# A change to a kernel

A Trainium2 kernel in raw Bass. Each change is traced through the code before it is run; then its result is given, and at the end why.

## The inputs

From the reference program:

~~~python
kernel_name = 'mk_decoder_postln_d2_seqx_r8_69ca25'
~~~

The reference program's inputs, by name, type and shape:

~~~text
x: float32 [4, 256, 256]
ctx_512: float32 [4, 256, 64]
L0_attn_w_q: float32 [256, 2048]
L0_attn_b_q: float32 [2048]
L0_attn_w_k: float32 [256, 2048]
L0_attn_b_k: float32 [2048]
L0_attn_w_v: float32 [256, 2048]
L0_attn_b_v: float32 [2048]
L0_attn_w_o: float32 [2048, 256]
L0_attn_b_o: float32 [256]
L0_xattn_Wq: float32 [64, 64]
L0_xattn_Wk: float32 [64, 64]
L0_xattn_gamma_raw: float32 []
L0_ffn_weight: float32 [256, 256]
L0_ffn_scale: float32 [256]
L0_ffn_expert_masks: float32 [32, 256, 256]
L0_ffn_router_w: float32 [32, 256]
L1_attn_Wq: float32 [256, 2048]
L1_attn_Wk: float32 [256, 512]
L1_attn_Wv: float32 [256, 512]
L1_attn_Wo: float32 [2048, 256]
L1_attn_head_scale: float32 [1, 16, 1, 1]
L1_xattn_W_k: float32 [64, 64]
L1_xattn_b_k: float32 [64]
L1_xattn_ln_gamma: float32 [256]
L1_xattn_ln_beta: float32 [256]
L1_ffn_w_router: float32 [256, 16]
L1_ffn_we1: float32 [16, 256, 128]
L1_ffn_we3: float32 [16, 256, 128]
L1_ffn_we2: float32 [16, 128, 256]
L1_ffn_ws1: float32 [256, 512]
L1_ffn_ws3: float32 [256, 512]
L1_ffn_ws2: float32 [512, 256]
~~~

## The kernel

This version passes the check below. Parts that the changes do not touch are left out, as marked.

~~~python
import concourse.bass as bass
from concourse import mybir
from contextlib import ExitStack
F32 = mybir.dt.float32
F32R = mybir.dt.float32r
BF16 = mybir.dt.bfloat16
ALU = mybir.AluOpType
ACT = mybir.ActivationFunctionType
AX = mybir.AxisListType
P = 128
B, T, D = 4, 256, 256
NT = B * T // P
# ... lines 13 to 15 left out
BANK = 512
# ... lines 17 to 19 left out
PASS_STEPS, STEPS = HEADS // 2, GROUP // 2
PAIRS_OF_HEADS = 2 * PASS_STEPS
SCALE = DH ** -0.5
DC = 64
EPS = 1e-5
EXPERTS0 = 32
# ... lines 26 to 29 left out
HALF_TILES = (range(0, NT // 2), range(NT // 2, NT))
# ... lines 31 to 62 left out
        sb = lambda name, shape, dt=F32: ctx.enter_context(nc.sbuf_tensor(name, shape, dt))
# ... lines 64 to 69 left out
        c.sim = sb("sim", [P, NT, T])
# ... lines 71 to 81 left out
        c.small = sb("small", [P, 2, KC * D])
# ... lines 83 to 93 left out
        c.raw = {n: sb(f"raw_{n}", [DH, GROUP, D] if n == "o" else [P, KC, GROUP * DH]) for n in "qkvo"}
        c.spare = sb("spare", [P, 4, 2 * BANK])
        c.masks = Masks(c)
        c.grouping = Grouping(c, sb)
# ... lines 98 to 108 left out
LOW = slice(DC, 2 * DC)
# ... lines 110 to 114 left out
def keep_warm(c, count, bank=3):
# ... lines 116 to 118 left out
class Beginning:
    def __init__(self, c):
        self.c, self.nc, self.a = c, c.nc, c.a
    def __enter__(self):
        c = self.c
        self.memory = ExitStack()
        sb = lambda name, shape, dt=F32: self.memory.enter_context(c.nc.sbuf_tensor(f"su_{name}", shape, dt))
# ... lines 126 to 132 left out
        S = lambda name: c.sem(f"su_{name}")
        self.s_x = [S(f"x{h}") for h in range(2)]
# ... lines 135 to 169 left out
    def load_x(self, sp, h):
        sp.dma_start(self.c.x[:, 4 * h:4 * h + 4], self.a["x"][2 * h:2 * h + 2].rearrange("b (t p) d -> p (b t) d", p=P)).then_inc(self.s_x[h], 16)
    def turn_x(self, pe, h):
        c = self.c
        pe.wait_ge(self.s_x[h], 16)
# ... lines 175 to 245 left out
    def high(self, act):
# ... lines 247 to 254 left out
        small = c.banks[2][:, 0:3 * DC].rearrange("k (i n) -> k i n", i=3)
        nc.scalar.activation(self.wt[:, :, 0], small, ACT.Copy)
        nc.scalar.activation(self.wt[:, :, 1], small, ACT.Copy)
        nc.scalar.activation(c.rt[:, :, :, 0], again(c.banks[2][:, 256:256 + KC * EXPERTS0].rearrange("p (k e) -> p k e", k=KC), EXPERTS0), ACT.Copy).then_inc(self.s_small_hi, 1)
# ... lines 259 to 266 left out
        for b in range(B):
            act.wait_ge(self.s_scores, b + 1)
            src = c.banks[1 + b][:].rearrange("p (h n) -> p h n", h=2)
            nc.scalar.activation(c.sim[:, 2 * b:2 * b + 2], src, ACT.Copy, scale=1.0 / 16).then_inc(self.s_sim, 1)
# ... lines 271 to 276 left out
    def low_x(self, dve, h):
        for k in range(KC):
            dve.wait_ge(self.s_x_hi, KC * h + k + 1)
            self.nc.vector.tensor_tensor(self.c.xt_lo[:, k, self.half(h)], self.c.banks[3 + k][:], f32(self.c.xt_hi[:, k, self.half(h)]), ALU.subtract).then_inc(self.s_x_lo, 1)
# ... lines 281 to 294 left out
    def low_others(self, dve):
        c, nc = self.c, self.nc
        for h in range(2):
            dve.wait_ge(self.s_ctx_hi, h + 1)
            nc.vector.tensor_tensor(self.ctxt_lo[:, self.half(h)], c.banks[h][:], f32(self.ctxt_hi[:, self.half(h)]), ALU.subtract).then_inc(self.s_ctx_lo, 1)
        dve.wait_ge(self.s_small_hi, 1)
        small = c.banks[2][LOW, 0:3 * DC].rearrange("k (i n) -> k i n", i=3)
        nc.vector.tensor_tensor(self.wt[LOW, :, 0], small, f32(self.wt[LOW, :, 0]), ALU.subtract)
        nc.vector.tensor_tensor(self.wt[LOW, :, 1], small, f32(self.wt[LOW, :, 1]), ALU.subtract)
        nc.vector.tensor_tensor(c.rt[:, :, :, 1], again(c.banks[2][:, 256:256 + KC * EXPERTS0].rearrange("p (k e) -> p k e", k=KC), EXPERTS0),
                                f32(c.rt[:, :, :, 0]), ALU.subtract).then_inc(self.s_small_lo, 1)
        self.low_x(dve, 1)
    def low_products(self, dve):
# ... lines 308 to 317 left out
        for h in range(2):
            dve.wait_ge(self.s_rows, h + 1)
            nc.vector.tensor_tensor(c.kv[:, 4 * h:4 * h + 4], c.banks[4 - 4 * h][:].rearrange("p (t n) -> p t n", t=4),
                                    c.rows[:, ROW_BK, 0:P].unsqueeze(1).broadcast_to([P, 4, P]), ALU.add).then_inc(self.s_kv, 1)
    def gamma(self, dve):
# ... lines 323 to 329 left out
        nc.vector.tensor_scalar(c.quarter[:], c.gamma[:], 0.25, None, ALU.mult).then_inc(self.s_ready, 1)
# ... lines 331 to 336 left out
class AttentionWeights:
    def __init__(self, c, layer):
        self.c, self.layer, self.rope = c, layer, layer == 1
# ... lines 340 to 344 left out
    def __enter__(self):
        self.memory = ExitStack()
        sb = lambda name, shape, dt=F32: self.memory.enter_context(self.c.nc.sbuf_tensor(f"a{self.layer}_{name}", shape, dt))
        S = lambda name: self.c.sem(f"a{self.layer}_{name}")
        shape = {n: [P, KC, self.width[n]] for n in "qkv"} | {"o": [DH, GROUP, D]}
        self.raw = {n: self.c.raw[n][:] if n == "o" else self.c.raw[n][:, :, 0:self.width[n]] for n in "qkvo"}
# ... lines 351 to 370 left out
    def units(self, s):
        if self.rope:
            first, ahead = s % PASS_STEPS == 0, s % STEPS and (s + 1) % PASS_STEPS
# ... lines 374 to 378 left out
        if self.rope and n in "qk":
            return (self.s_raw_odd if g % 2 else self.s_raw)[n], (g // 2 + 1) * 16
        return self.s_raw[n], (g + 1) * 16
    def gather(self, pool, half):
        for i in range(STAGES):
            pool.wait_ge(self.s_stored[i], 16 * stored(i, half))
        for t in HALF_TILES[half]:
            place = self.c.grouping.place[:, t:t + 1]
            self.c.nc.gpsimd.indirect_dma_start(self.got[t], None, self.c.y_sorted[half], bass.IndirectOffsetOnAxis(place, 0)).then_inc(self.s_got[t], 16)
# ... lines 388 to 398 left out
    def root(self, pool, half):
# ... lines 400 to 403 left out
        nc.gpsimd.tensor_tensor(norm.rstd[:, part], norm.shifted[:, part], self.c.half_neg[:, part], ALU.pow).then_inc(norm.s_rstd, 1)
# ... lines 405 to 408 left out
    def first_loads(self, sp, which="kqvo"):
# ... lines 410 to 416 left out
    def split(self, pool, parts, done):
        nc = self.c.nc
        for hi, lo, raw in parts:
            n = self.own.inc(nc.gpsimd.tensor_tensor(hi, raw, self.c.one[:].unsqueeze(1).broadcast_to(list(raw.shape)), ALU.mult))
        pool.wait_ge(self.own.sem, n)
        for hi, lo, raw in parts:
            last = nc.gpsimd.tensor_tensor(lo, raw, f32(hi), ALU.subtract)
        last.then_inc(done, 1)
# ... lines 425 to 442 left out
    def second_splits(self, pool):
        self.split_all(pool, "v", 0, self.s_split_v)
class Masks:
    PAIRS, RAW = EXPERTS0 // 2, 2
    def __init__(self, c):
        self.c, self.nc = c, c.nc
# ... lines 449 to 458 stand in the diff
        if pair == 0:
            sp.wait_ge(self.s_spare, 1)
        elif pair >= self.RAW:
            sp.wait_ge(self.s_masked, pair - self.RAW + 1)
        for e in range(2):
            sp.dma_start(self.raw[pair % self.RAW][:, e], self.c.a["L0_ffn_expert_masks"][2 * pair + e].rearrange("(k p) i -> p k i", p=P)).then_inc(self.s_raw[pair % self.RAW], 16)
    def mask(self, pool, pair):
        pool.wait_ge(self.s_raw[pair % self.RAW], (pair // self.RAW + 1) * 32)
        wide = self.c.tern[:].unsqueeze(1).broadcast_to([P, 2, KC, D])
        self.nc.gpsimd.tensor_tensor(self.masked[pair], self.raw[pair % self.RAW], wide, ALU.mult).then_inc(self.s_masked, 1)
NORM_STEP, TURN_STEP = 4, 5
KEEP_STEP, KEPT_STEP, FIRST_NORM_STEP, X_STEP, FLAT_STEP, LOGITS_STEP, RANK_STEP = 6, 8, 9, 10, 11, 12, 13
# ... lines 471 to 485 left out
        if not rope and s in EARLY:
# ... lines 487 to 498 left out
def attention(c, layer, weights, beginning=None):
    nc, a = c.nc, c.a
    rope = layer == 1
    KH, units = weights.KH, weights.units
    s_raw, s_split_proj, s_split_v, s_split_o = weights.s_raw, weights.s_split_proj, weights.s_split_v, weights.s_split_o
    LAST = PAIRS_OF_HEADS - 1
# ... lines 505 to 521 left out
    with ExitStack() as ctx:
        sb = lambda name, shape, dt=F32: ctx.enter_context(nc.sbuf_tensor(f"a{layer}_{name}", shape, dt))
# ... lines 524 to 539 left out
        S = lambda name: c.sem(f"a{layer}_{name}")
# ... lines 541 to 548 left out
        if not rope:
            s_tanh, s_kept, s_kept_t, s_residual = S("tanh"), S("kept"), S("kept_t"), S("residual")
# ... lines 551 to 562 left out
        def _(sp):
# ... lines 564 to 570 left out
            for g in range(1, LAST_GROUP + 1):
# ... lines 572 to 586 left out
                if not rope and g == 1:
                    sp.dma_start(grouping.numbers[:], a["numbers"][:, 0:HALF_NT]).then_inc(grouping.s_numbers, 16)
# ... lines 589 to 592 left out
        def _(pool):
# ... lines 594 to 611 left out
            def ternary():
                pool.wait_ge(c.s_ffn_weight, 16)
                nc.gpsimd.tensor_scalar(c.clipped[:], c.ffn_weight[:], 2.0, 1.0, ALU.mult, ALU.min)
                pool.drain()
                nc.gpsimd.tensor_scalar(c.ffn_weight[:], c.clipped[:], -1.0, 12582912.0, ALU.max, ALU.add)
                pool.drain()
                nc.gpsimd.tensor_scalar(c.tern[:], c.ffn_weight[:], -12582912.0, None, ALU.add)
# ... lines 619 to 630 stand in the diff
            whole = c.one[:].broadcast_to([P, NTOK])
            values = c.kv[:].rearrange("p t n -> p (t n)")
            weighted = values
            def split_keys(part):
                if part == 0:
                    nc.gpsimd.tensor_tensor(c.kv_hi[:].rearrange("p t n -> p (t n)"), values, whole, ALU.mult)
                    nc.gpsimd.tensor_scalar(c.kvt_mean[:], c.kvt_sum[:], -1.0 / T, None, ALU.mult)
# ... lines 638 to 647 left out
                elif part == 3:
# ... lines 649 to 651 left out
                    nc.gpsimd.tensor_tensor(c.kvg_lo[:], weighted, f32(c.kvg_hi[:]), ALU.subtract).then_inc(c.masks.s_spare, 1)
# ... lines 653 to 660 left out
                weights.gather(pool, 1)
            for s in range(LAST + 1):
                if not rope and s % STEPS:
# ... lines 664 to 678 stand in the diff
                    split_o(s // STEPS)
                if s % STEPS == 0 and s < LAST - 1 and not rope:
                    split_v(s // STEPS + 1)
                if not rope and s == 0:
                    pool.wait_ge(c.s_rows, 4 * 16)
                    nc.gpsimd.tensor_tensor(c.x[:], c.x[:], c.rows[:, ROW_BO].unsqueeze(1).broadcast_to([P, NT, D]), ALU.add).then_inc(s_residual, 1)
                if rope and s == NORM_STEP - 1:
                    weights.root(pool, 1)
                if not rope and s % STEPS and s // STEPS < 4:
                    split_keys(s // STEPS)
                if not rope:
# ... lines 690 to 695 stand in the diff
                n = number[step, s, u]
                if n >= RING:
                    pe.wait_ge(s_taken, n - RING + 1)
# ... lines 699 to 797 left out
            def last_output(heads):
                pe.wait_ge(s_split_o, LAST_GROUP + 1)
                pe.wait_ge(s_taken, taken("pv", LAST - 1 + (heads.stop - 1) // 2, (heads.stop - 1) % 2))
                for u in range(2):
                    pe.wait_ge(s_exp, LAST * NT + B + 2 * u)
# ... lines 803 to 818 left out
            def kept_transposes(half):
                pe.wait_ge(s_kept, half + 1)
                if half:
                    pe.wait_ge(s_taken, taken("pv", LAST, 1))
# ... lines 823 to 859 left out
            for s in range(LAST + 1):
# ... lines 861 to 869 left out
                first = 1 if rope and count else 2
# ... lines 871 to 978 left out
        def _(dve):
# ... lines 980 to 1005 left out
            def peaks(s):
                for i in range(3):
# ... lines 1008 to 1010 left out
                    mask = c.causal[:, 2 - width // P:].rearrange("p m k -> p (m k)")
# ... lines 1012 to 1020 left out
            def pv(s):
                for j in range(2):
# ... lines 1023 to 1029 left out
                    nc.vector.scalar_tensor_tensor(ot_lo[:, at], ring_bank("pv", s, j)[:], factor, f32(ot_hi[:, at]), op,
                                                   ALU.subtract).then_inc(s_taken, 1)
            def turn():
                for k in range(KC):
                    dve.wait_ge(weights.s_turn_hi, k + 1)
                    nc.vector.tensor_tensor(c.xt_lo[:, k, HALF:], ring_bank("turn", 0, k)[:], f32(c.xt_hi[:, k, HALF:]), ALU.subtract).then_inc(s_taken, 1)
# ... lines 1036 to 1041 left out
            def threshold(tile, begin, end):
                if rope or tile >= NT:
                    return
                if begin == 0:
                    nc.vector.tensor_copy(work[0][:], c.sim[:, tile])
                for op in range(begin, end):
# ... lines 1048 to 1050 left out
                        nc.vector.max(top8[:], work[r % 2][:])
                    elif r < ROUNDS - 1:
                        nc.vector.match_replace(work[1 - r % 2][:], top8[:], work[r % 2][:], -3e38)
# ... lines 1054 to 1060 stand in the diff
            def search(ops):
                for op in range(searched[0], searched[0] + ops):
                    threshold(SEARCHED[op // (2 * ROUNDS)], op % (2 * ROUNDS), op % (2 * ROUNDS) + 1)
                searched[0] += ops
            def middle(half):
                dve.wait_ge(s_tanh, half + 1)
                nc.vector.tensor_scalar(doubled[half], doubled[half], 1.0, c.quarter[:], ALU.add, ALU.mult)
            def keep(half, tiles):
# ... lines 1069 to 1072 left out
                if tiles.stop == HALF_TILES[half].stop:
                    last.then_inc(s_kept, 1)
            def symmetric(half):
                for u in range(B // 2):
                    b = 2 * half + u
                    dve.wait_ge(s_kept_t, b + 1)
                    rows = c.sim[:, 2 * b:2 * b + 2].rearrange("p t n -> p (t n)")
                    bank = c.banks[4 + b] if half else ring_bank("kept", 0, u)
                    last = nc.vector.tensor_tensor(rows, rows, bank[:], ALU.add)
# ... lines 1082 to 1098 stand in the diff
                    grouping.norm1.moments(dve, lambda t: c.x[:, t], 0)
                elif s == X_STEP:
                    for k in range(KC):
                        dve.wait_ge(s_early_hi, k + 1)
                        nc.vector.tensor_tensor(c.xt_lo[:, k, 0:HALF], ring_bank("turn", 0, k)[:], f32(c.xt_hi[:, k, 0:HALF]), ALU.subtract).then_inc(s_taken, 1)
                elif s == FLAT_STEP:
                    dve.wait_ge(grouping.s_flat, 1)
                    nc.vector.memset(grouping.total[:], 0.0).then_inc(s_taken, 1)
# ... lines 1107 to 1138 left out
            for s in range(LAST + 1):
# ... lines 1140 to 1152 left out
                if not late:
# ... lines 1154 to 1167 left out
                    if s < LAST - 1 and not (rope and count):
# ... lines 1169 to 1171 left out
                if late:
                    for u in range(1, count):
                        if u == 2:
                            inverses(s + 1)
# ... lines 1176 to 1181 stand in the diff
                    if not rope and s == 1:
                        dve.wait_ge(s_residual, 1)
                if s % STEPS and s < LAST:
# ... lines 1185 to 1189 left out
                            search(BETWEEN)
                        output(s // STEPS, u, ring_bank("o", s // STEPS, u))
                if rope and s % STEPS and s < NORM_STEP:
# ... lines 1193 to 1200 stand in the diff
                output(LAST_GROUP, u, c.banks[u])
class Norm:
    def __init__(self, c, name, sb, summed=False):
# ... lines 1204 to 1207 left out
        self.stats, self.mv = sb(f"{name}_stats", [P, NT, 6]), sb(f"{name}_mv", [P, NT, 2])
        self.shifted, self.rstd = sb(f"{name}_shifted", [P, NT]), sb(f"{name}_rstd", [P, NT])
# ... lines 1210 to 1219 left out
    def means(self, pool):
        for half in range(2):
            part = slice(HALF_TILES[half].start, HALF_TILES[half].stop)
            pool.wait_ge(self.s_sum, half + 1)
            self.nc.gpsimd.tensor_scalar(self.neg_mean[:, part], self.sums[:, part], -1.0 / D, None, ALU.mult).then_inc(self.s_mean, 1)
# ... lines 1225 to 1245 left out
    def apply(self, dve, half, s_done):
        self.wait(dve, half)
        for t in HALF_TILES[half]:
            x = self.c.x[:, t]
            mean, op = (self.neg_mean[:, t:t + 1], ALU.add) if self.summed else (self.mv[:, t, 0:1], ALU.subtract)
            self.nc.vector.tensor_scalar(x, x, mean, self.rstd[:, t:t + 1], op, ALU.mult).then_inc(s_done, 1)
class Transposed:
# ... lines 1253 to 1266 left out
    def dve(self, dve, halves=range(2)):
        for n, h, k in self.order(halves):
            dve.wait_ge(self.s_hi, self.base + n + 1)
            cols = slice(h * HALF, (h + 1) * HALF)
            self.nc.vector.tensor_tensor(self.c.xt_lo[:, k, cols], self.c.banks[4 + n][:], f32(self.c.xt_hi[:, k, cols]), ALU.subtract).then_inc(self.s_lo, 1)
    def wait(self, pe, half=1):
# ... lines 1273 to 1275 left out
class Router:
    def __init__(self, c, name, sb, w, experts, raw_banks, out, flat=None):
        self.c, self.nc, self.w, self.experts, self.raw_banks, self.out = c, c.nc, w, experts, raw_banks, out
        self.flat = flat if flat is not None else sb(f"{name}_flat", [2 * experts, NTOK])[:]
        self.s_raw, self.s_flat, self.s_logits = (c.sem(f"{name}_{n}") for n in ("raw", "flat", "logits"))
# ... lines 1281 to 1284 left out
        for half, bank in enumerate(self.raw_banks):
# ... lines 1286 to 1299 left out
    def act(self, act):
        for half, bank in enumerate(self.raw_banks):
            act.wait_ge(self.s_raw, half + 1)
            self.nc.scalar.activation(self.flat[:, half * HALF:(half + 1) * HALF], bank[0:2 * self.experts], ACT.Copy).then_inc(self.s_flat, 1)
SLOTS0 = 64
TILES0 = 39
CHUNK = BANK // SLOTS0
HALF_CHUNKS = -(-TILES0 // CHUNK)
CHUNKS = 2 * HALF_CHUNKS
HALF_NT = NT // 2
# ... lines 1310 to 1315 left out
class Grouping:
    def __init__(self, c, sb):
        self.c, self.nc = c, c.nc
        self.norm1, self.norm2 = (Norm(c, f"b_norm{i}", sb) for i in (1, 2))
        self.place, self.gain = sb("place", [P, NT], mybir.dt.uint32), sb("gain", [P, NT])
        self.numbers, self.chosen = sb("numbers", [P, HALF_NT, EXPERTS0]), sb("chosen", [P, HALF_NT + 1, EXPERTS0], BF16)
# ... lines 1322 to 1339 stand in the diff
        row = self.c.sim[0:1, HALF_NT * h:HALF_NT * h + 3].rearrange("p t n -> p (t n)").bitcast(BF16)
        return row[:, 0:TILES0 * EXPERTS0].rearrange("p (j e) -> p j e", e=EXPERTS0)
    def turn(self, pe, h, k, bank, done):
        pe.wait_ge(self.s_x, HALF_NT * (h + 1))
        for t in range(HALF_NT):
            last = self.nc.tensor.transpose(bank[:, t * P:(t + 1) * P], self.c.x[:, HALF_NT * h + t, k * P:(k + 1) * P], self.c.ident[:])
        last.then_inc(done, 1)
    def raw(self, pe, h, bank):
# ... lines 1348 to 1353 left out
    def logits(self, pe, h, bank):
# ... lines 1355 to 1359 left out
    def rank(self, pe, h, bank):
        pe.wait_ge(self.s_chosen, h + 1)
        out = bank[:, 0:(HALF_NT + 1) * EXPERTS0]
        self.nc.tensor.matmul(out, self.earlier[:], self.chosen[:].rearrange("p t e -> p (t e)"), start=True, stop=False)
        for t in range(HALF_NT):
            later = HALF_NT - t
            last = self.nc.tensor.matmul(out[:, (t + 1) * EXPERTS0:], self.every[:], self.chosen[:, t:t + 1].broadcast_to([P, later, EXPERTS0]),
                                         start=False, stop=t == HALF_NT - 1)
        last.then_inc(self.s_rank, 1)
    def flatten(self, act, h, bank):
# ... lines 1370 to 1378 stand in the diff
        for t in HALF_TILES[h]:
            where = bass.IndirectOffsetOnAxis(self.place[:, t:t + 1], 0)
            self.nc.gpsimd.indirect_dma_start(self.c.sorted_rows[h], where, self.c.x[:, t], None).then_inc(self.s_scattered[h], 16)
    def constants(self, dve):
        nc = self.nc
        nc.vector.memset(self.chosen[:, HALF_NT], 0.0)
        nc.vector.memset(self.every[:], 1.0)
        nc.vector.memset(self.ones[:], 1.0)
        nc.vector.memset(self.magic[:, 0:1], MAGIC)
        nc.vector.memset(self.magic[:, 1:2], -MAGIC)
        nc.vector.memset(self.tile_expert[:, TILES0:], 0.0)
        nc.vector.tensor_scalar(self.earlier[:], self.c.causal[:, 1], 0.0, None, ALU.is_lt)
        dve.wait_ge(self.s_numbers, 16)
        nc.vector.tensor_copy(self.tile_number[:, 0:EXPERTS0], self.numbers[0:1, 0])
        nc.vector.tensor_scalar(self.tile_number[:, EXPERTS0:], self.numbers[0:1, 0, 0:TILES0 + 1 - EXPERTS0], float(EXPERTS0), None, ALU.add)
        dve.drain()
        nc.vector.tensor_scalar(self.numbers[:], self.numbers[:], -float(EXPERTS0), None, ALU.add)
    def first_norm(self, dve, h, tiles):
        c = self.c
        self.norm1.wait(dve, h)
        for t in tiles:
            self.nc.vector.scalar_tensor_tensor(c.x[:, t], c.x[:, t], self.norm1.rstd[:, t:t + 1], c.sim[:, t], ALU.mult, ALU.add)
    def second_moments(self, dve, h):
        dve.drain()
        self.norm2.moments(dve, lambda t: self.c.x[:, t], h)
    def second_norm(self, dve, h, tiles):
        c, norm2 = self.c, self.norm2
        norm2.wait(dve, h)
        for t in tiles:
            self.nc.vector.scalar_tensor_tensor(c.x[:, t], c.x[:, t], norm2.mv[:, t, 0:1], norm2.rstd[:, t:t + 1].broadcast_to([P, D]), ALU.subtract, ALU.mult).then_inc(self.s_x, 1)
    def wide(self, v):
# ... lines 1410 to 1454 stand in the diff
        self.nc.vector.reciprocal(self.gain[:, HALF_NT * h:HALF_NT * (h + 1)], self.total[:])
    def compare(self, dve, h):
        nc = self.nc
        dve.drain()
        nc.vector.tensor_tensor(self.hits(h), self.through[0:1].unsqueeze(1).broadcast_to([1, TILES0, EXPERTS0]),
                                self.tile_number[:, 0:TILES0].unsqueeze(2).broadcast_to([1, TILES0, EXPERTS0]), ALU.is_le)
    def find(self, dve, h):
        nc = self.nc
        dve.drain()
        nc.vector.tensor_reduce(self.tile_expert[:, 0:TILES0], self.hits(h), AX.X, ALU.add)
        dve.drain()
        nc.vector.tensor_scalar(self.tile_expert[:, 0:TILES0], self.tile_expert[:, 0:TILES0], float(EXPERTS0 - 1), float(D), ALU.min, ALU.mult)
        dve.drain()
        nc.vector.tensor_copy(self.column[h][:], self.tile_expert[:]).then_inc(self.s_column, 1)
def graph_and_masked_experts(c, weights):
    nc, a = c.nc, c.a
    PAIRS = EXPERTS0 // 2
    YBANKS, YSTEPS, SIDE = 3, CHUNKS * CHUNK // 2, c.banks[3]
    grouping = c.grouping
    with ExitStack() as ctx:
        sb = lambda name, shape, dt=F32: ctx.enter_context(nc.sbuf_tensor(f"b_{name}", shape, dt))
# ... lines 1476 to 1480 left out
        masked, s_masked = c.masks.masked, c.masks.s_masked
        w = sb("w", [P, KC, EXPERTS0, D], F32R)
        w_flat = w[:].rearrange("p k e d -> p (k e d)")
        homes = [c.kvt[:], flat_of(c.kv[:])] + [c.spare[:, i] for i in range(4)]
# ... lines 1485 to 1488 left out
        S = lambda name: c.sem(f"b_{name}")
# ... lines 1490 to 1505 left out
        def _(sp):
            def store(r):
# ... lines 1508 to 1510 left out
                first = half * HALF_CHUNKS * CHUNK
                rows = slice((tiles.start - first) * SLOTS0, (tiles.stop - first) * SLOTS0)
                sp.dma_start(c.y_sorted[half][rows].rearrange("(u p) d -> p u d", p=SLOTS0),
                             staged[r % STAGES][:, 0:len(tiles) * D].rearrange("p (u d) -> p u d", d=D)).then_inc(s_stored[r % STAGES], 16)
            def load(q):
                if q in TAKEN_FROM:
# ... lines 1517 to 1525 stand in the diff
            sp.wait_ge(s_turned, 8)
            for q in range(2, HALF_CHUNKS):
                load(q)
            sp.wait_ge(s_turned, PAIRS)
# ... lines 1530 to 1532 left out
            sp.wait_ge(grouping.s_scattered[1], 16 * HALF_NT)
# ... lines 1534 to 1547 left out
        def _(pool):
            grouping.norm1.root(pool, 1, factor=c.less_sq[:])
            grouping.norm2.root(pool, 1)
# ... lines 1551 to 1558 stand in the diff
            def turn(pair):
                pe.wait_ge(s_masked, pair + 1)
                if pair >= 2:
                    pe.wait_ge(s_w, pair - 1)
                bank = c.banks[pair % 2][:].bitcast(BF16)
# ... lines 1564 to 1578 left out
            def products(q):
                pe.wait_ge(s_xt_lo, XT + KC * (q + 1))
                half, first_tile = q // HALF_CHUNKS, q % HALF_CHUNKS * CHUNK
# ... lines 1582 to 1589 stand in the diff
                    if j % 2 == 0 and m >= YBANKS:
                        pe.wait_ge(s_y, m - YBANKS + 1)
                    out = c.banks[m % YBANKS][0:SLOTS0, j % 2 * D:(j % 2 + 1) * D]
                    at = chunk_cols(q).start + j * SLOTS0
                    for k in range(KC):
                        moving = w_flat[:, bass.ds(columns[j] + k * EXPERTS0 * D, D)]
                        nc.tensor.matmul(out, c.xt_hi[:, k, at:at + SLOTS0], moving, start=k == 0, stop=False)
# ... lines 1597 to 1607 left out
            grouping.raw(pe, 1, SIDE)
            for pair in range(14, PAIRS):
                turn(pair)
            grouping.logits(pe, 1, SIDE)
            pe.wait_ge(grouping.s_column, 1)
            pe.wait_ge(s_w, PAIRS)
            turn_chunk(0)
# ... lines 1615 to 1620 stand in the diff
            turned3.wait(pe, 0)
        @block.scalar
        def _(act):
            def copied(pair):
                act.wait_ge(s_turned, pair + 1)
                nc.scalar.activation(w[:, :, 2 * pair:2 * pair + 2], c.banks[pair % 2][:].bitcast(BF16).rearrange("p (k e d) -> p k e d", k=KC, e=2), ACT.Copy).then_inc(s_w, 1)
            def high(q):
                if q >= 2:
                    act.wait_ge(s_out, CHUNK // 2 * (q - 1))
# ... lines 1630 to 1632 left out
            def evict(m):
# ... lines 1634 to 1638 left out
                nc.scalar.activation(staged[r % STAGES][:, part:part + width], c.banks[m % YBANKS][0:SLOTS0, 0:width], ACT.Copy).then_inc(s_y, 1)
# ... lines 1640 to 1659 left out
        def _(dve):
            def low(q):
                for k, bank in enumerate(chunk_banks(q)):
                    dve.wait_ge(s_xt_hi, XT + KC * q + k + 1)
# ... lines 1664 to 1673 stand in the diff
                nc.vector.tensor_tensor(c.xt_lo[:, k, HALF:], c.banks[6 + k][:], f32(c.xt_hi[:, k, HALF:]), ALU.subtract).then_inc(s_xt_lo, 1)
            grouping.choose(dve, 1, SIDE, s_done)
            low(0)
            low(1)
            grouping.put(dve, 1, SIDE, s_done)
# ... lines 1679 to 1690 left out
def cross_and_experts(c):
# ... lines 1692 to 1696 left out
    with ExitStack() as ctx:
        sb = lambda name, shape, dt=F32: ctx.enter_context(nc.sbuf_tensor(f"d_{name}", shape, dt))
# ... lines 1699 to 1706 left out
        logits = sb("logits", [P, NT, EXPERTS1])
        best, others, more = sb("best", [P, NT, 8]), sb("others", [P, NT, EXPERTS1]), sb("more", [P, NT, EXPERTS1])
        above, likely = sb("above", [P, NT, EXPERTS1]), sb("likely", [P, NT, EXPERTS1])
        total, weight = sb("total", [P, NT]), sb("weight", [P, NT])
        gate, primed = sb("gate", [P, NT, PIECES]), sb("primed", [P, 1])
        raw = [sb(f"raw{i}", [P, 3, D]) for i in range(2)]
# ... lines 1713 to 1715 left out
        S = lambda name: c.sem(f"d_{name}")
# ... lines 1717 to 1728 left out
        def _(sp):
            sp.wait_ge(c.s_added, c.added)
            sp.dma_start(wr[:], a["L1_ffn_w_router"].rearrange("(k p) e -> p k e", p=P)).then_inc(s_wr, 16)
            def load(j, done, first, third, second):
                sp.wait_ge(s_split_up, done)
                sp.dma_start(raw[j][:, 0].rearrange("p (k n) -> p k n", k=KC), first).then_inc(s_raw_up[j], 16)
                sp.dma_start(raw[j][:, 1].rearrange("p (k n) -> p k n", k=KC), third).then_inc(s_raw_up[j], 16)
                sp.wait_ge(s_split_down, done)
                sp.dma_start(raw[j][:, 2], second).then_inc(s_raw_down[j], 16)
# ... lines 1738 to 1750 left out
        def _(pool):
# ... lines 1752 to 1759 left out
            def split(j, part, done):
# ... lines 1761 to 1763 left out
                nc.gpsimd.tensor_tensor(w_lo[j][:, part], raw[j][:, part], f32(w_hi[j][:, part]), ALU.subtract).then_inc(done, 1)
# ... lines 1765 to 1772 left out
            def low(i, j):
                for half in range(2):
                    pool.wait_ge(s_h_hi, i * 4 + (2 * j + half + 1))
                    cols = slice(half * HALF, (half + 1) * HALF)
                    nc.gpsimd.tensor_tensor(h_lo[j][:, cols], act_full[j][:, cols], f32(h_hi[j][:, cols]), ALU.subtract).then_inc(s_h_lo, 1)
# ... lines 1778 to 1858 left out
        def _(act):
# ... lines 1860 to 1877 left out
            nc.scalar.activation(likely[:], above[:], ACT.Exp).then_inc(s_likely, 1)
# ... lines 1879 to 1892 left out
        def _(dve):
# ... lines 1894 to 1899 left out
            nc.vector.tensor_tensor(wr_split[:, :, :, 1], again(wr[:], EXPERTS1), f32(wr_split[:, :, :, 0]), ALU.subtract).then_inc(s_wr_lo, 1)
# ... lines 1901 to 1903 left out
            for h in range(2):
                dve.wait_ge(s_ot_hi, h + 1)
                cols = slice(h * HALF, (h + 1) * HALF)
                nc.vector.tensor_tensor(ot[LOW, cols], c.banks[h][LOW], f32(ot[LOW, cols]), ALU.subtract).then_inc(s_ot_lo, 1)
            for half in range(2):
# ... lines 1909 to 1917 left out
                nc.vector.tensor_scalar(peak[:, part], peak[:, part], -1.0, None, ALU.mult).then_inc(s_peak, 1)
            for half in range(2):
                part = slice(HALF_TILES[half].start, HALF_TILES[half].stop)
                dve.wait_ge(s_exp, HALF_TILES[half].stop)
# ... lines 1922 to 1930 left out
            wide = lambda v: v.broadcast_to([P, NT, EXPERTS1])
# ... lines 1932 to 1937 left out
            nc.vector.tensor_tensor(above[:], logits[:], wide(best[:, :, 0:1]), ALU.subtract).then_inc(s_above, 1)
# ... lines 1939 to 1957 left out
            flat = gate[:].rearrange("p t e -> p (t e)")
            def hidden(i, j):
                for half in range(2):
# ... lines 1961 to 1963 left out
                    nc.vector.tensor_tensor(act_full[j][:, cols], silu[:, half], c.banks[2 * half + 1][:], ALU.mult).then_inc(s_h, 1)
# ... lines 1965 to 1992 left out
def constants():
    import numpy as np
    freq = (1.0 / np.float32(10000.0) ** (np.arange(0, DH, 2, dtype=np.float32) / np.float32(DH))).astype(np.float32)
    angle = np.arange(T, dtype=np.float32)[None, :] * freq[:, None]
    cos, sin = np.cos(angle).astype(np.float32), np.sin(angle).astype(np.float32)
    return {
        "ident": np.eye(P, dtype=np.float32),
        "causal": np.triu(np.full((P, P), -1e30, np.float32), 1),
        "numbers": np.tile(np.arange(EXPERTS0, dtype=np.float32), (P, NT, 1)),
        "cos": np.concatenate([cos, cos]),
        "sin": np.concatenate([sin, -sin]),
    }
# ... lines 2005 to 2020 left out
~~~

## The check

Each version is built for the chip and then run in the instruction-level simulator with its race detector on. The run must end, and the outputs must be finite and agree with the reference within bounds. A version can fail by a data race, a semaphore race, a deadlock, NaN or inf, wrong values, a read of memory that it has not written, or a refusal by the build. The simulator fills memory that was never written with NaN and refuses most reads of bytes that still belong to an earlier tile.

## Change 1, to the kernel above

~~~diff
--- before.py
+++ after.py
@@ -449,10 +449,10 @@
         as_pair = lambda ap: ap.rearrange("p (e k d) -> p e k d", e=2, k=KC)
         flat = lambda ap: ap.rearrange("p k n -> p (k n)")
         self.raw = [as_pair(flat(c.kv[:])), as_pair(c.kvt[:])]
-        homes = [flat(home).bitcast(BF16) for home in (c.spare[:], c.small[:], c.raw["v"][:], c.raw["o"][:], c.raw["q"][:])]
+        homes = [flat(home).bitcast(BF16) for home in (c.spare[:], c.small[:], c.raw["v"][:], c.raw["q"][:], c.raw["o"][:])]
         size = 2 * KC * D
         self.masked = [as_pair(home[:, at:at + size]) for home in homes for at in range(0, home.shape[-1], size)]
-        self.AFTER_VALUES, self.AFTER_OUTPUT = 10, 12
+        self.AFTER_VALUES, self.AFTER_QUERIES, self.AFTER_OUTPUT = 10, 12, 14
         self.s_raw = [c.sem(f"mask_raw{i}") for i in range(self.RAW)]
         self.s_spare, self.s_masked = c.sem("mask_spare"), c.sem("masked")
     def load(self, sp, pair):
@@ -619,12 +619,13 @@
                 nc.gpsimd.memset(c.minus_two[:], -2.0)
                 pool.drain()
                 nc.gpsimd.tensor_tensor(c.less_sq[:], c.one_less[:], c.minus_two[:], ALU.pow)
-            MASKED_AT = {10: (0, 1), 12: (2, 3), 13: (4, 5), 14: range(6, c.masks.AFTER_OUTPUT), LAST: range(c.masks.AFTER_OUTPUT, c.masks.PAIRS)}
+            MASKED_AT = {10: (0, 1), 12: (2, 3), 13: (4, 5), 14: range(6, c.masks.AFTER_QUERIES), LAST: range(c.masks.AFTER_OUTPUT, c.masks.PAIRS)}
             def masks(s):
                 for pair in MASKED_AT.get(s, ()):
                     if pair == 0:
                         pool.wait_ge(s_kept, 1)
                     if pair == c.masks.AFTER_OUTPUT:
+                        pool.wait_ge(s_kept, 2)
                         pool.drain()
                     c.masks.mask(pool, pair)
             batches = lambda ap: ap[:].rearrange("p (b t) -> p b t", b=B)
@@ -664,15 +665,17 @@
                     split_o(s // STEPS)
                 if rope and s % STEPS == 0 and s + 2 <= LAST:
                     rotate(s + 2)
-                if not rope and s == KEPT_STEP - 1:
+                if not rope and s == KEEP_STEP - 1:
                     ternary()
                     pool.drain()
                 if not rope and s == FIRST_NORM_STEP:
                     grouping.norm1.root(pool, 0, factor=c.less_sq[:])
+                    grouping.early_first_norm(pool)
                 if s + 3 <= LAST:
                     split_proj(s + 3)
                 if not rope and s == FIRST_NORM_STEP:
                     grouping.norm2.root(pool, 0)
+                    grouping.early_second_norm(pool)
                 if rope and s % STEPS and s + 2 <= LAST:
                     rotate(s + 2)
                 if rope and s % STEPS == 0:
@@ -690,6 +693,9 @@
                     masks(s)
                 if not rope and s == RANK_STEP + 1:
                     grouping.scatter(pool, 0)
+                    pool.drain()
+                    for pair in range(c.masks.AFTER_QUERIES, c.masks.AFTER_OUTPUT):
+                        c.masks.mask(pool, pair)
         @block.tensor
         def _(pe):
             def claim(step, s, u):
@@ -1054,7 +1060,7 @@
                     else:
                         nc.vector.tensor_copy(c.thr[:, tile:tile + 1], top8[:, (KEEP - 1) % 8:(KEEP - 1) % 8 + 1])
             PART, BETWEEN = 2 * ROUNDS // STEPS, 4
-            OPS = {KEEP_STEP: 5, KEPT_STEP: 2, FIRST_NORM_STEP: 0, X_STEP: 2, FLAT_STEP: 3, LOGITS_STEP: 2, RANK_STEP: 0, LAST - 1: 0, LAST: 0}
+            OPS = {KEEP_STEP: 5, KEPT_STEP: 2, FIRST_NORM_STEP: 2, X_STEP: 2, FLAT_STEP: 3, LOGITS_STEP: 0, RANK_STEP: 0, LAST - 1: 0, LAST: 0}
             FIRST_SEARCHED = NT // 2 - 1
             SEARCHED = [t for t in range(NT) if t != FIRST_SEARCHED]
             searched = [0]
@@ -1082,17 +1088,13 @@
                     if not half:
                         last.then_inc(s_taken, 1)
             def beside(s, u):
-                pair = range(2 * u, 2 * u + 2)
                 if s == KEEP_STEP and u == 0:
                     middle(0)
                 elif s == KEEP_STEP and u < 3:
                     keep(0, range(2 * u - 2, 2 * u))
-                elif s == FIRST_NORM_STEP and u < 2:
-                    grouping.first_norm(dve, 0, pair)
-                elif s == FIRST_NORM_STEP and u == 2:
+                elif s == FIRST_NORM_STEP and u == 0:
+                    dve.wait_ge(grouping.s_first, 1)
                     grouping.second_moments(dve, 0)
-                elif s == X_STEP and u < 2:
-                    grouping.second_norm(dve, 0, pair)
             def early(s):
                 if s == KEPT_STEP:
                     symmetric(0)
@@ -1176,6 +1178,11 @@
                         proj(s + 2, u)
                 if s == LAST - 1 or s < LAST and late and count < 3:
                     inverses(s + 1)
+                if not rope and s == LAST - 1:
+                    grouping.compare(dve, 0)
+                    grouping.find(dve, 0)
+                if not rope and s == KEEP_STEP - 2:
+                    grouping.constants(dve)
                 if rope and s == PASS_STEPS - 2:
                     for u in range(NT // 2):
                         values(1, u)
@@ -1193,8 +1200,6 @@
                     weights.sums(dve, range(NT // 2 + s - 1, NT // 2 + s + 1))
                 if rope and s == TURN_STEP:
                     turn()
-                if not rope and s == KEEP_STEP - 1:
-                    grouping.constants(dve)
             if not rope:
                 symmetric(1)
             for u in range(2):
@@ -1322,18 +1327,18 @@
         self.earlier, self.every = sb("earlier", [P, P], BF16), sb("every", [P, P], BF16)
         self.segments, self.through, self.ones = sb("segments", [P, EXPERTS0]), sb("through", [P, EXPERTS0]), sb("ones", [P, EXPERTS0])
         self.magic = sb("magic", [P, 2])
-        self.top, self.first, self.total, self.place_f = (sb(n, [P, HALF_NT]) for n in ("top", "first", "total", "place_f"))
+        self.top, self.first, self.total = (sb(n, [P, HALF_NT]) for n in ("top", "first", "total"))
         self.tile_number, self.tile_expert = sb("tile_number", [1, TILES0 + 1]), sb("tile_expert", [1, TILES0 + 1])
         self.column = [sb(f"column{h}", [1, TILES0 + 1], mybir.dt.int32) for h in range(2)]
         S = lambda name: c.sem(f"b_{name}")
         self.s_numbers, self.s_x, self.s_raw, self.s_flat, self.s_logits = S("numbers"), S("x"), S("raw"), S("flat"), S("logits")
         self.s_above, self.s_likely, self.s_chosen, self.s_rank, self.s_place, self.s_column = (S(n) for n in ("above", "likely", "chosen", "rank", "place", "column"))
         self.s_scattered = [S(f"scattered{h}") for h in range(2)]
+        self.s_first = S("first")
     def scratch(self, h):
-        tile = lambda i: self.c.sim[:, HALF_NT * h + i]
-        grid = lambda ap: ap.rearrange("p (t e) -> p t e", e=EXPERTS0)
+        tile = self.c.sim[:, HALF_NT * h + 2]
         size = HALF_NT * EXPERTS0
-        return grid(tile(2)[:, 0:size]), grid(tile(2)[:, size:2 * size]), grid(tile(3)[:, 0:size]), tile(0)[:, 0:size + EXPERTS0]
+        return [tile[:, i * size:(i + 1) * size].rearrange("p (t e) -> p t e", e=EXPERTS0) for i in range(2)]
     def flat(self, h):
         return self.c.sim[0:2 * EXPERTS0, HALF_NT * h:HALF_NT * h + 2].rearrange("p t n -> p (t n)")
     def hits(self, h):
@@ -1370,9 +1375,21 @@
         act.wait_ge(self.s_raw, h + 1)
         self.nc.scalar.activation(self.flat(h), bank[0:2 * EXPERTS0], ACT.Copy).then_inc(self.s_flat, 1)
     def exp(self, act, h):
-        found, above, likely, ranks = self.scratch(h)
+        above, likely = self.scratch(h)
         act.wait_ge(self.s_chosen, h + 1)
         self.nc.scalar.activation(likely, above, ACT.Exp).then_inc(self.s_likely, 1)
+    def early_first_norm(self, pool):
+        c = self.c
+        pool.drain()
+        for t in HALF_TILES[0]:
+            self.nc.gpsimd.tensor_scalar(c.x[:, t], c.x[:, t], self.norm1.rstd[:, t:t + 1], None, ALU.mult)
+        pool.drain()
+        self.nc.gpsimd.tensor_tensor(c.x[:, 0:HALF_NT], c.x[:, 0:HALF_NT], c.sim[:, 0:HALF_NT], ALU.add).then_inc(self.s_first, 1)
+    def early_second_norm(self, pool):
+        c, norm2 = self.c, self.norm2
+        pool.drain()
+        for t in HALF_TILES[0]:
+            self.nc.gpsimd.tensor_scalar(c.x[:, t], c.x[:, t], norm2.mv[:, t, 0:1], norm2.rstd[:, t:t + 1], ALU.subtract, ALU.mult).then_inc(self.s_x, 1)
     def scatter(self, pool, h):
         pool.wait_ge(self.c.s_blank[h], 16)
         pool.wait_ge(self.s_place, h + 1)
@@ -1410,45 +1427,49 @@
         return v[:].unsqueeze(2).broadcast_to([P, HALF_NT, EXPERTS0])
     def choose(self, dve, h, bank, done):
         nc = self.nc
-        found, above, likely, ranks = self.scratch(h)
+        above, likely = self.scratch(h)
         dve.wait_ge(self.s_logits, h + 1)
         logits = bank[:, 0:HALF_NT * EXPERTS0].rearrange("p (t e) -> p t e", t=HALF_NT)
         nc.vector.tensor_reduce(self.top[:], logits, AX.X, ALU.max)
         dve.drain()
-        nc.vector.tensor_tensor(above, logits, self.wide(self.top), ALU.subtract).then_inc(done, 1)
-        dve.drain()
-        nc.vector.scalar_tensor_tensor(found, above, 0.0, self.numbers[:], ALU.is_ge, ALU.mult)
-        dve.drain()
-        nc.vector.tensor_reduce(self.first[:], found, AX.X, ALU.min)
-        dve.drain()
-        nc.vector.tensor_tensor(self.chosen[:, 0:HALF_NT], found, self.wide(self.first), ALU.is_equal).then_inc(self.s_chosen, 1)
+        nc.vector.tensor_tensor(logits, logits, self.wide(self.top), ALU.subtract)
+        dve.drain()
+        nc.vector.tensor_copy(above, logits)
+        nc.vector.scalar_tensor_tensor(logits, logits, 0.0, self.numbers[:], ALU.is_ge, ALU.mult)
+        dve.drain()
+        nc.vector.tensor_reduce(self.first[:], logits, AX.X, ALU.min)
+        dve.drain()
+        nc.vector.tensor_tensor(self.chosen[:, 0:HALF_NT], logits, self.wide(self.first), ALU.is_equal).then_inc(self.s_chosen, 1)
+        dve.drain()
+        nc.vector.memset(self.total[:], 0.0).then_inc(done, 1)
     def put(self, dve, h, bank, done):
         nc = self.nc
-        found, above, likely, ranks = self.scratch(h)
+        size = HALF_NT * EXPERTS0
+        ranks = bank[:, 0:size].rearrange("p (t e) -> p t e", t=HALF_NT)
+        counts, places = bank[:, size:size + EXPERTS0], bank[:, size:size + HALF_NT]
         segments, through = self.segments, self.through
         dve.wait_ge(self.s_rank, h + 1)
-        nc.vector.tensor_copy(ranks, bank[:, 0:(HALF_NT + 1) * EXPERTS0]).then_inc(done, 1)
-        dve.drain()
-        size = HALF_NT * EXPERTS0
-        nc.vector.tensor_scalar(segments[:], ranks[:, size:], 1.0 / SLOTS0, 0.5 - 0.5 / SLOTS0, ALU.mult, ALU.add)
+        nc.vector.tensor_scalar(counts, counts, 1.0 / SLOTS0, 0.5 - 0.5 / SLOTS0, ALU.mult, ALU.add)
         for i in range(2):
             dve.drain()
-            nc.vector.tensor_tensor(segments[:], segments[:], self.magic[:, i:i + 1].broadcast_to([P, EXPERTS0]), ALU.add)
-        dve.drain()
-        nc.vector.tensor_tensor_scan(through[:], self.ones[:], segments[:], 0.0, ALU.mult, ALU.add)
-        dve.drain()
-        nc.vector.tensor_tensor(segments[:], through[:], segments[:], ALU.subtract)
+            nc.vector.tensor_tensor(counts, counts, self.magic[:, i:i + 1].broadcast_to([P, EXPERTS0]), ALU.add)
+        dve.drain()
+        nc.vector.tensor_tensor_scan(through[:], self.ones[:], counts, 0.0, ALU.mult, ALU.add)
+        dve.drain()
+        nc.vector.tensor_tensor(segments[:], through[:], counts, ALU.subtract)
         dve.drain()
         wide_row = segments[:].unsqueeze(1).broadcast_to([P, HALF_NT, EXPERTS0])
-        nc.vector.scalar_tensor_tensor(found, wide_row, float(SLOTS0), ranks[:, 0:size].rearrange("p (t e) -> p t e", t=HALF_NT), ALU.mult, ALU.add)
-        dve.drain()
-        nc.vector.tensor_tensor(found, found, self.chosen[:, 0:HALF_NT], ALU.mult)
-        dve.drain()
-        nc.vector.tensor_reduce(self.place_f[:], found, AX.X, ALU.add)
-        dve.drain()
-        nc.vector.tensor_copy(self.place[:, HALF_NT * h:HALF_NT * (h + 1)], self.place_f[:]).then_inc(self.s_place, 1)
+        nc.vector.scalar_tensor_tensor(ranks, wide_row, float(SLOTS0), ranks, ALU.mult, ALU.add)
+        dve.drain()
+        nc.vector.tensor_tensor(ranks, ranks, self.chosen[:, 0:HALF_NT], ALU.mult)
+        dve.drain()
+        nc.vector.tensor_reduce(places, ranks, AX.X, ALU.add)
+        dve.drain()
+        nc.vector.tensor_copy(self.place[:, HALF_NT * h:HALF_NT * (h + 1)], places).then_inc(self.s_place, 1)
+        dve.drain()
+        nc.vector.memset(self.first[:], 0.0).then_inc(done, 1)
     def weigh(self, dve, h):
-        found, above, likely, ranks = self.scratch(h)
+        above, likely = self.scratch(h)
         dve.wait_ge(self.s_likely, h + 1)
         self.nc.vector.tensor_reduce(self.total[:], likely, AX.X, ALU.add)
         dve.drain()
@@ -1517,9 +1538,9 @@
                     sp.wait_ge(s_xt, XT + KC * (TAKEN_FROM[q] + 1))
                 sp.dma_start(sorted_x[q], c.sorted_rows[q // HALF_CHUNKS][q % HALF_CHUNKS * BANK:(q % HALF_CHUNKS + 1) * BANK].rearrange("(t p) d -> p t d", p=P)).then_inc(s_sorted[load_of[q % HALF_CHUNKS]], 16)
             sp.wait_ge(c.s_added, c.added)
+            sp.wait_ge(s_masked, PAIRS)
             for sem in c.finished:
                 sp.sem_clear(sem)
-            sp.wait_ge(s_masked, PAIRS)
             sp.wait_ge(grouping.s_scattered[0], 16 * HALF_NT)
             for q in range(0, 2):
                 load(q)
@@ -1551,8 +1572,8 @@
             grouping.scatter(pool, 1)
             pool.wait_ge(s_turned, PAIRS)
             weights.first_splits(pool)
+            weights.second_splits(pool)
             weights.gather(pool, 0)
-            weights.second_splits(pool)
             weights.root(pool, 0)
         @block.tensor
         def _(pe):
@@ -1582,8 +1603,6 @@
                 _, columns = nc.values_load_multi_w_load_instructions(grouping.column[half][0:1, first_tile:first_tile + CHUNK], engines=[mybir.EngineType.PE], min_val=0, max_val=(EXPERTS0 - 1) * D,
                                                                       skip_runtime_bounds_check_because="VectorE counts at least 0 experts and takes at most the last")
                 for j in range(tiles_in(q)):
-                    if j == CHUNK // 2 and q == 0:
-                        grouping.rank(pe, 1, SIDE)
                     if j == CHUNK // 2 and q == CHUNKS - 1:
                         turned3.pe(pe, s_norm3, HALF_NT, range(1))
                     m = (q * CHUNK + j) // 2
@@ -1615,6 +1634,8 @@
             for q in range(CHUNKS):
                 if q + 1 < CHUNKS:
                     turn_chunk(q + 1)
+                if q == 0:
+                    grouping.rank(pe, 1, SIDE)
                 if q == HALF_CHUNKS:
                     pe.wait_ge(grouping.s_column, 2)
                 products(q)
@@ -1664,10 +1685,8 @@
                     nc.vector.tensor_tensor(c.xt_lo[:, k, chunk_cols(q)], bank[:], f32(c.xt_hi[:, k, chunk_cols(q)]), ALU.subtract).then_inc(s_xt_lo, 1)
             dve.drain()
             grouping.norm1.moments(dve, lambda t: c.x[:, t], 1)
-            grouping.compare(dve, 0)
             grouping.first_norm(dve, 1, HALF_TILES[1])
             grouping.second_moments(dve, 1)
-            grouping.find(dve, 0)
             grouping.second_norm(dve, 1, HALF_TILES[1])
             for k in range(KC):
                 dve.wait_ge(s_xt_hi, k + 1)
~~~

### Trace

1. The diff in order.
- Masks: homes become spare, small, raw v, raw q, raw o; `AFTER_QUERIES` is 12 and `AFTER_OUTPUT` is 14.
- `MASKED_AT`: step 14 does pairs 6..11, LAST does 14..15, and pair 14 first waits `s_kept` 2.
- Pool loop: `ternary` moves from `KEPT_STEP - 1` to `KEEP_STEP - 1`; GpSimd gets half 0's first and second norms; pairs 12..13 follow `scatter(pool, 0)`.
- `OPS`: two entries exchange 0 and 2.
- `beside`: the DVE norms of half 0 go, and a wait on the new `s_first` comes.
- DVE loop: `compare` and `find` for half 0 enter at LAST-1; `constants` moves from step 5 to step 4.
- Grouping: `place_f` goes, `scratch` shrinks to one sim tile, and `choose` and `put` work in the PSUM bank.
- Second block: SP waits `s_masked` before its clears; `second_splits` precedes `gather`; `rank(pe, 1, SIDE)` moves before `products(0)`; DVE loses `compare` and `find` of half 0.

2. Mask homes. A pair takes 2·KC·D = 1024 bf16. Spare has 4·1024 fp32, which is pairs 0..7. Small has 2·512 fp32, pairs 8..9. Sixteen pairs then leave two each for v, q and o: 10..11, 12..13, 14..15. The constants 10, 12 and 14 match. Pool's order is 0..11, 12, 13, 14, 15, so `load`'s wait on `s_masked` at `pair - RAW + 1` and `mask`'s wait on `s_raw` stay in sequence.

3. Is raw q free at step 14? The MASKED_AT keys give LAST = 15 (step 14 and LAST are distinct, after RANK_STEP 13, and PAIRS_OF_HEADS is even). `if s + 3 <= LAST: split_proj(s + 3)` runs last at s = 12, on Pool itself, and `split` ends in reads of `raw` on that queue. The added `pool.drain()` after the scatter precedes pair 12. The q load that feeds the last split was waited for by that split. Layer 1's reload is in omitted SP lines, near the wait `s_turned` PAIRS.

4. Can the wait `s_kept` 2 hang? DVE increments `s_kept` at the end of each half in `keep`. At LAST Pool has nothing after this that `keep(1)` would need: `split_o` stands before `masks(s)` in the loop. Could SP clear `s_kept` while Pool still waits? SP now executes `sp.wait_ge(s_masked, PAIRS)` before the clears, and pair 15 is masked only after Pool's wait. The clear is ordered, which accounts for that moved line.

5. GpSimd first norm, step 9. `norm1.root(pool, 0, ...)` follows DVE's moments. At KEPT_STEP DVE does `symmetric(0)`, then `grouping.norm1.moments`, so the sim tiles 0..3 that the new add reads were written earlier on the same FIFO queue. The drain separates rstd from the scaling, and a second drain separates scaling from the add. All operands are fp32 in SBUF, with `[P, 1]` pointer scalars; no PSUM operand reaches GpSimd.

6. Does `s_first` close a cycle? DVE at step 9, u = 0 waits for Pool's add. Pool needs DVE's moments of step 8 and the usual splits before it. The old DVE code also waited here for `norm1.rstd`, produced by Pool at the same place. DVE then makes the norm2 moments; Pool, after `split_proj(12)`, runs `norm2.root` and the second norm. No later DVE work is needed for it by printed lines.

7. `s_x`: Pool now gives 4 for half 0 and DVE gives 4 for half 1. PE's wait is `HALF_NT * (h + 1)`, 4 then 8. Could DVE's four meet the wait for 4? DVE waits `s_early_hi` at X_STEP, downstream of PE's turn of half 0, long before `second_norm(dve, 1, ...)`. The scatter's reads of x are behind `s_place`, whose chain passes through that turn. Closed.

8. `OPS`: 2 leaves LOGITS_STEP and 2 enters FIRST_NORM_STEP, so the nominal sum is unchanged; the line that applies it is left out. Searches at step 9 come after half 0 was kept at step 6. `constants` at step 4 waits `s_numbers`, whose load sits at g == 1. `ternary` at step 5 waits `s_ffn_weight`; that load is left out, so no finding rests on it.

9. `choose` in PSUM. `logits` is the only PSUM input of each instruction, and writes are fp32, as the Trainium skill's PSUM page requires. After the subtraction a drain stands; `tensor_copy(above, logits)` then reads and `scalar_tensor_tensor(logits, logits, ...)` overwrites with no drain between. Is that a hazard? It is write-after-read on DVE. The vector engine page of the Trainium skill says the next op starts after the pipe empties, and its stale-data warning concerns read-after-write. The reads come first in program order, and the overwriting instruction reads `logits` itself, so likely not. Every later read of a fresh result has a drain.

10. Bank release. `done` is raised by a memset of `total` after `is_equal` and a drain, so the bank's last reader is finished; the count stays one per `choose`. PE's `rank` on SIDE waits `s_chosen` 2, raised by that last reader, so its write follows. Does wiping `total` harm? `weigh` rewrites it by `tensor_reduce` before the reciprocal.

11. `put`: ranks are columns 0..127, counts 128..159, places 128..131. Places overwrite counts only after `segments = through - counts` and further drains. The scan reads `ones` from SBUF and counts from PSUM. The final copy to uint32 goes to SBUF. The release memset of `first` comes after a drain, with the same single increment. Rounding by `magic` happens in fp32 words, as before.

12. `scratch`: above is tile 2, columns 0..127; likely is columns 128..255. `hits` spans 39·32 bf16 = 2496 bytes = 624 fp32 of row 0: tiles 0, 1 and columns 0..111 of tile 2. It now overlaps `above`, where it formerly overlapped `found`. ACT's exp reads `above`. Is `compare` behind it? `weigh` waits `s_likely`, which would order this; its place relative to `compare` for both halves is in omitted lines. For half 0 `compare` stands at step 14, two steps after the logits. For half 1 the omitted tail decides. The suspicion stays open.

13. `compare` and `find` at step 14. `through` is from `put(0)`; the scatter at RANK_STEP + 1 needs its place, which fits a `put` at 13. `flat` in tiles 0..1 was read by PE before `s_logits`, which DVE awaited. `tile_number` is from step 4. `s_column` is then 1, which PE awaits later; the other grouping semaphores (`s_place`, `s_chosen`) already carry counts over the clear.

14. Second block. PE issues `turn_chunk(0)`, `turn_chunk(1)`, then `rank`; DVE performs `choose(1)` before `low(0)`, so `s_chosen` 2 does not depend on products. DVE's `put(1)` after `low(1)` gets its rank sooner. With `second_splits` ahead of `gather(pool, 0)`, Pool waits only for the v load; nothing printed makes that load wait for a gather. The removed DVE pair carried no wait.

15. Forecast. No certain fault was found. The riskiest new access is `hits` over `above`; `dve.wait_ge(self.s_likely, h + 1)` closes it if `weigh` comes first, which the printed lines leave open. The second risk is the earlier `s_ffn_weight` wait. The norms, semaphores and PSUM rewrites all close, so a pass is the likelier result, with a data race next.

Verdict before the run: it passes the check (chance of passing: 69 in 100).

### Result

The version passed the check.

## Why change 1 passed

A near version failed with a semaphore race:

~~~text
SemaphoreRace: SP (I-4143) clears semaphore 183:a0_kept from 2 to 0 and is not ordered after Pool (I-476)'s wait for it >= 2, which this update can make false again: on hardware the wait may pass before that, after it, or never.
~~~

From that version to this one:

~~~diff
--- before.py
+++ after.py
@@ -1539,7 +1539,7 @@
                 sp.dma_start(sorted_x[q], c.sorted_rows[q // HALF_CHUNKS][q % HALF_CHUNKS * BANK:(q % HALF_CHUNKS + 1) * BANK].rearrange("(t p) d -> p t d", p=P)).then_inc(s_sorted[load_of[q % HALF_CHUNKS]], 16)
             sp.wait_ge(c.s_added, c.added)
+            sp.wait_ge(s_masked, PAIRS)
             for sem in c.finished:
                 sp.sem_clear(sem)
-            sp.wait_ge(s_masked, PAIRS)
             sp.wait_ge(grouping.s_scattered[0], 16 * HALF_NT)
             for q in range(0, 2):
~~~

The place most easily broken is the semaphore behind Pool's new `pool.wait_ge(s_kept, 2)` before pair 14. SP later zeroes some of the first attention's semaphores, `s_kept` among them, with `sp.sem_clear(sem)`.

Here `sp.wait_ge(s_masked, PAIRS)` stands ahead of that loop. `PAIRS` is 16, and each `mask` call gives one increment. Pairs 14 and 15 are masked on Pool's queue after its wait, so a count of 16 proves that the wait has passed.

The near version differs only in having that line after the loop, leaving `sp.wait_ge(c.s_added, c.added)` as the printed wait in front. Its message names the pair: SP clears `a0_kept` from 2 to 0 "and is not ordered after Pool (I-476)'s wait for it >= 2". An early clear can leave Pool waiting for a value that does not return.

The deciding rule comes from the message: a clear must be ordered after every wait that it can make false again. The kernel before the change had SP's later line too, but lacked Pool's wait for 2, so that pair did not exist.

The in-place PSUM work has one PSUM input per instruction, fp32 words, and a drain before each read of a fresh result.

On a chip. No chip run of this version is shown, and a pass in the simulator leaves that open.

The trace in hindsight. The forecast was right. Step 4 decided it: it asked whether SP could clear `s_kept` while Pool waits, and closed on the moved `s_masked` line, as the near run confirms.

Step 9 is false in "the next op starts after the pipe empties": the skill's vector engine page limits that to a held instruction, and says that one not held starts earlier. The reuse there is a read followed by a same-address read and write, and the run reported no race on it.

Steps 3, 8, 12 and 13 rested partly on left-out lines: `HEADS` behind LAST = 15, the `s_ffn_weight` load, the place of `weigh`, the place of `put`. In the simulator, the pass settles the doubts of steps 8 and 12: no hang, and no race on `above`.

To carry over. When a change adds a wait on a semaphore that another engine later clears, check that the clearing engine first waits, directly or through a chain of other engines' waits, for something that the new waiter signals only after its wait. A wait placed after the clear does not count.
